# A change to a kernel

A Trainium2 kernel in raw Bass. Each change is traced through the code before it is run; then its result is given, and at the end why.

## The inputs

From the reference program:

~~~python
kernel_name = 'mk_adaln_d1_jaxref_r8_2d4b5d'
~~~

The reference program's inputs, by name, type and shape:

~~~text
L0_attn_hidden_states: float32 [4, 1024, 256]
L0_attn_w_qkv: float32 [768, 256]
L0_attn_b_qkv: float32 [768]
L0_attn_w_out: float32 [256, 256]
L0_attn_b_out: float32 [256]
L0_ffn_down_w: float32 [256, 128]
L0_ffn_down_b: float32 [128]
L0_ffn_up_w: float32 [128, 256]
L0_ffn_up_b: float32 [256]
L0_ffn_router_w: float32 [256, 8]
L0_ffn_router_b: float32 [8]
L0_ffn_shared_w1: float32 [128, 128]
L0_ffn_shared_b1: float32 [128]
L0_ffn_shared_w2: float32 [128, 128]
L0_ffn_shared_b2: float32 [128]
L0_ffn_core_w: float32 [256, 256]
L0_ffn_core_b: float32 [256]
L0_ffn_e0_w1: float32 [128, 128]
L0_ffn_e0_b1: float32 [128]
L0_ffn_e0_w2: float32 [128, 128]
L0_ffn_e0_b2: float32 [128]
L0_ffn_e1_w1: float32 [128, 256]
L0_ffn_e1_b1: float32 [256]
L0_ffn_e1_w2: float32 [256, 128]
L0_ffn_e1_b2: float32 [128]
L0_ffn_e2_w1: float32 [128, 384]
L0_ffn_e2_b1: float32 [384]
L0_ffn_e2_w2: float32 [384, 128]
L0_ffn_e2_b2: float32 [128]
L0_ffn_e3_w1: float32 [128, 512]
L0_ffn_e3_b1: float32 [512]
L0_ffn_e3_w2: float32 [512, 128]
L0_ffn_e3_b2: float32 [128]
L0_ffn_e4_w1: float32 [128, 128]
L0_ffn_e4_b1: float32 [128]
L0_ffn_e4_w2: float32 [128, 128]
L0_ffn_e4_b2: float32 [128]
L0_ffn_e5_w1: float32 [128, 256]
L0_ffn_e5_b1: float32 [256]
L0_ffn_e5_w2: float32 [256, 128]
L0_ffn_e5_b2: float32 [128]
L0_ffn_e6_w1: float32 [128, 384]
L0_ffn_e6_b1: float32 [384]
L0_ffn_e6_w2: float32 [384, 128]
L0_ffn_e6_b2: float32 [128]
L0_ffn_e7_w1: float32 [128, 512]
L0_ffn_e7_b1: float32 [512]
L0_ffn_e7_w2: float32 [512, 128]
L0_ffn_e7_b2: float32 [128]
L0_c: float32 [4, 256]
L0_wmod: float32 [256, 1536]
~~~

## The kernel

This version passes the check below. Parts that the changes do not touch are left out, as marked.

~~~python
import concourse.bass as bass
from concourse import mybir
from contextlib import ExitStack
B, S, D, L = 4, 1024, 256, 128
P = 128
DC = D // P
TB = S // P
CH = 512
HB = S // CH
NCH = B * HB
TC = CH // P
HID = [128, 256, 384, 512, 128, 256, 384, 512]
E = len(HID)
# ... lines 14 to 27 left out
AX = mybir.AxisListType.X
class Chain:
# ... lines 30 to 35 left out
    def link(self, ins):
        self.eng.wait_ge(self.sem, self.mark(ins))
    def hold(self, ins, idle):
        hold(self.eng, self.sem, self.mark(ins), idle)
def hold(eng, sem, value, idle):
    eng.wait_ge(sem, value)
    eng.sem_inc(idle, 1)
# ... lines 43 to 52 left out
def adaln_block(nc, a, out):
    ctx = ExitStack()
    attn = ExitStack()
    K = Kept()
    K.hf_dram = nc.dram_tensor("hf_dram", (NCH, P, DC, CH), fp32, kind="Internal").ap()
    K.gates_dram = nc.dram_tensor("gates_dram", (NCH, TC, E, P), fp32, kind="Internal").ap()
    K.rows_dram = nc.dram_tensor("rows_dram", (B, 4, D), fp32, kind="Internal").ap()
    with ctx, attn:
        def keep(name, shape, dt=fp32, c=ctx):
            return c.enter_context(nc.sbuf_tensor(name, shape, dt))
        K.sems = lambda *names: [ctx.enter_context(nc.semaphore(n)) for n in names]
        K.idle = {}
        for e in ("dve", "pool", "pe", "sp"):
            K.idle[e], = K.sems("idle_" + e)
        K.x_all = keep("x_all", [P, B * TB, D])
        K.w1h = keep("w1h", [P, NU, P], fp32r)
        K.w1l = keep("w1l", [P, NU, P], fp32r)
        K.w2h = keep("w2h", [P, NU, L], fp32r)
        K.w2l = keep("w2l", [P, NU, L], fp32r)
        K.downh = keep("downh", [P, DC, L], fp32r)
        K.downl = keep("downl", [P, DC, L], fp32r)
        K.coreh = keep("coreh", [P, DC, D], fp32r)
        K.corel = keep("corel", [P, DC, D], fp32r)
        K.uph = keep("uph", [P, D], fp32r)
        K.upl = keep("upl", [P, D], fp32r)
        K.b1c = keep("b1c", [P, NU])
        K.a0c = keep("a0c", [P, NU])
        K.b2c = keep("b2c", [P, GROUPS])
        K.u0 = keep("u0", [P, E, L])
        K.downbc = keep("downbc", [P, 1])
        K.ident = keep("ident", [P, P])
        K.ones2 = keep("ones2", [P, 2])
        K.g0h = keep("g0h", [P, CH], fp32r)
        K.g0l = keep("g0l", [P, CH], fp32r)
        K.negc = keep("negc", [P, E])
        K.cb = keep("cb", [P, GROUPS])
        K.call = keep("call", [P, 1])
        K.rb_bc = keep("rb_bc", [P, E])
        K.iota8 = keep("iota8", [P, E])
        K.lt = keep("lt", [P, TB, 2 * E])
        K.lo8 = K.lt[:, :, 0:E]
        K.m8 = keep("m8", [P, TB, E])
        K.ix = keep("ix", [P, TB, E], u32)
        K.ixf = keep("ixf", [P, TB, 2])
        K.d8 = keep("d8", [P, TB, E])
        K.e8 = K.d8
        K.ssum = keep("ssum", [P, TB])
        K.dp = keep("dp", [P, TB])
        K.g0 = keep("g0", [P, TB])
        K.g1 = keep("g1", [P, TB])
        K.k0 = keep("k0", [P, TB, E])
        K.k1 = K.m8
        K.gates = K.k0
        K.gt = keep("gt", [TB * E, P])
        K.Ah = keep("Ah", [P, DC, D], fp32r, attn)
        K.Al = keep("Al", [P, DC, D], fp32r, attn)
        K.Mh = keep("Mh", [P, DC, D], fp32r, attn)
        K.Ml = keep("Ml", [P, DC, D], fp32r, attn)
        K.bqk = keep("bqk", [P, DC], fp32, attn)
        K.xhat = keep("xhat", [P, TB, D], fp32, attn)
        K.halfneg = keep("halfneg", [P, TB], fp32, attn)
        K.norm = {}
# ... lines 115 to 118 left out
        K.modc = keep("modc", [P, B, 4, DC], fp32, attn)
        K.rwp = keep("rwp", [P, DC, P], fp32r, attn)
        K.rwh = keep("rwh", [P, DC, P], fp32r, attn)
        (K.b1_in, K.x0_in, K.x_in, K.rows_stored, K.xvar_ready, K.xrstd_ready, K.xshift_ready, K.xhat_ready,
         K.lt_read, K.d_ready, K.e_ready, K.gates_ready, K.gt_ps, K.gt_made, K.gt_stored,
         K.h_split, K.dn_ps, K.gf_ready, K.g_ready, K.c_ps, K.c_made) = K.sems(
            "b1_in", "x0_in", "x_in", "rows_stored", "xvar_ready", "xrstd_ready", "xshift_ready", "xhat_ready",
            "lt_read", "d_ready", "e_ready", "gates_ready", "gt_ps", "gt_made", "gt_stored",
            "h_split", "dn_ps", "gf_ready", "g_ready", "c_ps", "c_made")
# ... lines 128 to 131 left out
def aggregate(v, dc, n, lo, hi, sem):
# ... lines 133 to 135 left out
    v.tensor_scalar(n.ve[:, lo:hi], n.mv[:, lo:hi, 1], LN_EPS, None, ALU.add).then_inc(sem, 1)
def shift(v, n, lo, hi, sem):
    v.scalar_tensor_tensor(n.nmr[:, lo:hi], n.mv[:, lo:hi, 0], -1.0, n.rstd[:, lo:hi], ALU.mult, ALU.mult).then_inc(sem, 1)
def normalise(nc, n, dst, t, src, sem):
    nc.scalar.activation(dst, src, ACT.Identity, scale=n.rstd[:, t:t + 1], bias=n.nmr[:, t:t + 1]).then_inc(sem, 1)
def route(v, dve, dc, K, f, part):
    every = [P, TB, E]
    if part == 0:
        dve.wait_ge(K.lt_read, f + 2)
        dc.link(v.tensor_tensor(K.lo8, K.lt[:, :, 0:E], K.lt[:, :, E:2 * E], ALU.add))
        dc.hold(v.tensor_tensor(K.lo8, K.lo8, K.rb_bc[:].unsqueeze(1).to_broadcast(every), ALU.add), K.idle["dve"])
# ... lines 147 to 154 left out
    elif part == 1:
        dve.wait_ge(K.e_ready, f * 2 + 1)
        dc.link(v.reduce_sum(K.ssum[:], K.e8[:], AX))
        dc.link(v.reciprocal(K.ssum[:], K.ssum[:]))
        dc.link(v.tensor_tensor(K.dp[:], K.e8[:, :, 1], K.e8[:, :, 0], ALU.subtract))
        v.tensor_tensor(K.dp[:], K.dp[:], K.ssum[:], ALU.mult).then_inc(K.d_ready, 1)
# ... lines 161 to 163 left out
    else:
        dve.wait_ge(K.e_ready, f * 2 + 2)
        dc.link(v.tensor_scalar(K.g0[:], K.g1[:], 1.0, None, ALU.add))
        dc.link(v.reciprocal(K.g0[:], K.g0[:]))
        dc.link(v.tensor_tensor(K.g1[:], K.g1[:], K.g0[:], ALU.mult))
        v.tensor_tensor(K.k0[:], K.k0[:], K.g0[:].unsqueeze(2).to_broadcast(every), ALU.mult)
        dc.link(v.tensor_tensor(K.k1[:], K.k1[:], K.g1[:].unsqueeze(2).to_broadcast(every), ALU.mult))
        v.tensor_tensor(K.gates[:], K.k0[:], K.k1[:], ALU.add).then_inc(K.gates_ready, 1)
# ... lines 172 to 175 left out
def turn_gates(nc, pe, K, f, dst):
    hold(pe, K.gates_ready, f + 1, K.idle["pe"])
# ... lines 178 to 186 left out
def prepare(nc, a, K):
    setup = ExitStack()
    with setup:
# ... lines 190 to 217 left out
        with nc.Block() as block:
            @block.sync
            def _(sp):
                wm = a["wmod"].rearrange("(c p) n -> p c n", p=P)
                sp.dma_start(wqkv[:], a["w_qkv"].rearrange("(c p) i -> p c i", p=P)).then_inc(wq_in, 16)
                sp.dma_start(wmod[:, :, 0:3 * D], wm[:, :, 0:3 * D]).then_inc(wmodA_in, 16)
                sp.dma_start(K.x_all[:, 0:TB, :], a["x"][0].rearrange("(p t) d -> p t d", t=TB)).then_inc(K.x0_in, 16)
                sp.dma_start(wmod[:, :, 3 * D:6 * D], wm[:, :, 3 * D:6 * D]).then_inc(wmodB_in, 16)
                for b in range(1, B):
                    sp.dma_start(K.x_all[:, b * TB:(b + 1) * TB, :],
                                 a["x"][b].rearrange("(p t) d -> p t d", t=TB)).then_inc(K.x_in, 16)
                sp.wait_ge(grow_made, 1)
                sp.dma_start(K.rows_dram, grow[:]).then_inc(K.rows_stored, 16)
# ... lines 231 to 250 left out
            def _(act):
# ... lines 252 to 261 left out
                act.dma_start(K.b2c[:, 0:1], a["shared_b2"].rearrange("(p n) -> p n", n=1)).then_inc(K.b1_in, 16)
                act.dma_start(K.downbc[:], a["down_b"].rearrange("(p n) -> p n", n=1)).then_inc(K.b1_in, 16)
                for e in range(E):
                    n, u = HID[e] // P, FIRST_UNIT[e + 1]
                    act.dma_start(K.b1c[:, u:u + n], a[f"e{e}_b1"].rearrange("(p n) -> p n", n=n)).then_inc(K.b1_in, 16)
                    act.dma_start(K.b2c[:, e + 1:e + 2], a[f"e{e}_b2"].rearrange("(p n) -> p n", n=1)).then_inc(K.b1_in, 16)
# ... lines 268 to 271 left out
            def _(dve):
# ... lines 273 to 277 left out
                dc.link(v.tensor_scalar(sig[:], sig[:], 1.0, None, ALU.add))
                dc.link(v.reciprocal(sig[:], sig[:]))
                v.tensor_tensor(sc[:], crow[:], sig[:], ALU.mult).then_inc(sc_made, 1)
# ... lines 281 to 301 left out
                def columns_read(n, sem):
                    dve.wait_ge(sem, 1)
                    for w in (0, 1):
                        for k in range(DC):
                            src = bank[n][:, (w * DC + k) * B:(w * DC + k + 1) * B]
                            v.tensor_scalar(K.modc[:, :, 2 * n + w, k], src, float(w), None, ALU.add)
                columns_read(0, modA_ps)
                dve.wait_ge(brow_ps, 1)
                v.tensor_tensor(bvo_bc[:], bank[7][:, 0:D], bo_bc[:], ALU.add)
# ... lines 311 to 314 left out
                for e, h in enumerate(HID):
                    v.tensor_scalar(K.rb_bc[:, e:e + 1], rbraw[:, e:e + 1], -COST_LAMBDA * (2 * L * h), None, ALU.add)
# ... lines 317 to 319 left out
                v.tensor_scalar(s, src, 0.0, 2.0, ALU.is_ge, ALU.mult)
                dc.link(v.tensor_scalar(g, src, -1.0, 0.25, ALU.mult, ALU.max))
                dc.link(v.tensor_tensor(g, src, g, ALU.max))
                dc.link(v.tensor_scalar(s, s, -1.0, None, ALU.add))
                dc.link(v.tensor_tensor(g, g, s, ALU.mult))
                v.tensor_tensor(grow[:, 3, :], grow[:, 0, :], bvo_bc[0:B, :], ALU.mult)
                dve.wait_ge(rows_in, 32)
                dc.link(v.tensor_tensor(grow[:, 2, :], upb[:], coreb[:], ALU.add))
                v.tensor_tensor(grow[:, 2, :], grow[:, 2, :], grow[:, 1, :], ALU.mult).then_inc(grow_made, 1)
# ... lines 329 to 380 left out
def attention(nc, a, K, attn):
# ... lines 382 to 412 left out
    ob = [psc.enter_context(nc.psum_tensor(f"ob{k}", [P, 512], fp32)) for k in range(2)]
# ... lines 414 to 417 left out
    c_bank = ob[1][:, D:D + 2 * E].rearrange("p (e two) -> p e two", two=2)[:, :, 0]
# ... lines 419 to 464 left out
    with nc.Block() as block:
        @block.sync
        def _(sp):
            sp.wait_ge(K.rows_stored, 16)
            sp.dma_start(gv_bc[:], K.rows_dram[:, 3, :].partition_broadcast(P)).then_inc(gv_in, 16)
            sp.dma_start(ga_bc[:], K.rows_dram[:, 0, :].partition_broadcast(P)).then_inc(ga_in, 16)
            for k, piece in enumerate(pieces):
                if k >= 2:
                    sp.wait_ge(w_taken, k - 1)
                sp.dma_start(staged(k), piece[0]).then_inc(w_in[k % 2], 16)
            sp.wait_ge(stored[0], (B - 1) * 16)
            sp.wait_ge(pt_ready, B * TB - 1)
            sp.dma_start(first_h, K.hf_dram[0]).then_inc(first_h_in, 16)
        @block.gpsimd
        def _(pool):
            g = nc.gpsimd
            pc = Chain(pool, p_s)
            def split_piece(k):
# ... lines 483 to 487 left out
                if scale != 1.0:
                    pc.link(g.tensor_scalar(wtmp[:].unsqueeze(1), raw, scale, 0.0, ALU.mult, ALU.add))
                    raw = wtmp[:].unsqueeze(1)
                pc.link(g.tensor_scalar(hi, raw, 1.0, 0.0, ALU.mult, ALU.add))
                pc.link(g.tensor_tensor(lo, raw, hi.bitcast(fp32), ALU.subtract))
                if expert is not None:
                    for j in range(shape[0]):
                        u = FIRST_UNIT[expert + 1] + j
                        pc.link(g.tensor_scalar(wtmp[:], raw[:, j, :], K.a0c[:, u:u + 1], 0.0, ALU.mult, ALU.add))
                        pc.link(g.tensor_tensor(K.u0[:, expert, :], K.u0[:, expert, :], wtmp[:], ALU.add))
# ... lines 498 to 504 left out
            for b in range(B):
                pool.wait_ge(xhat_ready, (b + 1) * TB)
                rows = x_all[:, b * TB:(b + 1) * TB, :]
                g.tensor_tensor(rows, rows, gv_bc[:, b:b + 1, :].to_broadcast([P, TB, D]), ALU.add).then_inc(xp_ready, 1)
# ... lines 509 to 515 left out
        def _(dve):
            v = nc.vector
            idle = K.idle["dve"]
# ... lines 519 to 534 left out
            def row_max(b, t):
                dve.wait_ge(sc_ready, b * TB + t + 1)
                dc.link(v.reduce_max(mx[:, t:t + 1], sc[:, t % 2, :], AX))
                v.tensor_scalar(negm[:, t:t + 1], mx[:, t:t + 1], -SCORE_SCALE, None, ALU.mult).then_inc(negm_ready, 1)
            def residual(b, t, gates_too):
# ... lines 540 to 543 left out
                dc.link(v.scalar_tensor_tensor(ot[:], ob[t % 2][:, 0:D], rinv[:, t:t + 1],
                                               ga_bc[:, bass.ds(b, 1), :].rearrange("p a d -> p (a d)"), ALU.mult, ALU.mult))
                v.tensor_tensor(row(b * TB + t), ot[:], row(b * TB + t), ALU.add).then_inc(x1_ready, 1)
            def stats1(b, t):
                hold(dve, x1_ready, b * TB + t + 1, idle)
                return v.bn_stats(norm["F"].stat[:, t, :], row(b * TB + t))
            def queries_low(p, n):
                half, c = n // 2, n % 2
                cols = slice(half * CH, (half + 1) * CH)
                dve.wait_ge(qh_ready, p * 4 + n + 1)
                v.scalar_tensor_tensor(ql[:, c, cols], quad[n], bqk[:, c:c + 1], qh[:, c, cols].bitcast(fp32),
                                       ALU.add, ALU.subtract).then_inc(ql_ready, 1)
            def values_low(p, n):
                dve.wait_ge(vh_ready, p * 4 + n + 1)
                pair = slice(2 * n, 2 * n + 2)
                v.tensor_tensor(vl[:, pair, :].rearrange("p t d -> p (t d)"), vbank[n],
                                vh[:, pair, :].rearrange("p t d -> p (t d)").bitcast(fp32), ALU.subtract).then_inc(vl_ready, 1)
            def take_logits(f):
                dve.wait_ge(lt_ready, (f + 1) * HB)
                v.tensor_copy(K.lt[:].rearrange("p t e -> p (t e)"), ob[0][:, 0:TB * 2 * E]).then_inc(lt_read, 1)
            def tiles(b, routed, more):
                nP, nF = norm["P"], norm["F"]
                for t in range(TB):
                    dve.wait_ge(pth_ready, b * TB + t + 1)
                    v.tensor_tensor(pTl[:].rearrange("p t q -> p (t q)"), ptp[:],
                                    pTh[:].rearrange("p t q -> p (t q)").bitcast(fp32), ALU.subtract).then_inc(ptl_ready, 1)
                    if t + 2 < TB:
                        row_max(b, t + 2)
                    if more and t >= TB - 2:
                        split_keys(b + 1, t - TB + 2)
                    if more and t == TB - 1:
                        queries_low(b + 1, 0)
                        queries_low(b + 1, 1)
                    if not more and t == TB - 1:
                        split_ffn(b, 0)
                    if t >= 2:
                        stats1(b, t - 2)
                    if t == 1:
                        dve.wait_ge(xp_ready, b + 1)
                    if t:
                        residual(b, t - 1, routed and t - 1 == GATES_TILE)
                    if routed and t < 3:
                        route(v, dve, dc, K, b - 1, t)
                    if more and t < 4:
                        for k in (2 * t, 2 * t + 1):
                            last = v.bn_stats(nP.stat[:, k, :], row((b + 1) * TB + k))
                        if t == 3:
                            dc.hold(last, idle)
                            aggregate(v, dc, nP, 0, TB, xvar_ready)
                    if t == 4:
                        v.tensor_copy(cur[:, 1].unsqueeze(1), modc[:, bass.ds(b, 1), 2:4, :]).then_inc(cur_ready, 1)
                        if more:
                            v.tensor_copy(cur[:, 0].unsqueeze(1), modc[:, bass.ds(b + 1, 1), 0:2, :]).then_inc(cur_ready, 1)
                            dve.wait_ge(xrstd_ready, b + 2)
                            shift(v, nP, 0, TB, xshift_ready)
                    if t == 5:
                        hold(dve, x1_ready, b * TB + 5, idle)
                        aggregate(v, dc, nF, 0, TC, fvar_ready)
                    if t == 6:
                        dve.wait_ge(frstd_ready, 2 * b + 1)
                        shift(v, nF, 0, TC, fshift_ready)
                stats1(b, TB - 2)
            def boundary(f, has_last, has_next):
                p, nP, nF = f + 1, norm["P"], norm["F"]
                if not has_last:
                    v.tensor_copy(cur[:, 0], modc[:, 0, 0:2, :]).then_inc(cur_ready, 1)
                    split_keys(p, 0)
                    split_keys(p, 1)
                    queries_low(p, 0)
                    queries_low(p, 1)
                if has_last:
                    residual(f, TB - 1, False)
                    dc.hold(stats1(f, TB - 1), idle)
                    aggregate(v, dc, nF, TC, TB, fvar_ready)
                if has_next:
                    queries_low(p, 2)
                    queries_low(p, 3)
                if has_last and not has_next:
                    dve.wait_ge(first_h_in, 16)
                    dc.link(v.tensor_copy(first_high, first_h))
                    v.tensor_tensor(first_low, first_h, first_high.bitcast(fp32), ALU.subtract).then_inc(K.h_split, 1)
                if has_last:
                    dve.wait_ge(frstd_ready, 2 * f + 2)
# ... lines 627 to 638 stand in the diff
                    values_low(p, 2)
                if has_last:
                    split_ffn(f, 1)
                if has_next:
                    values_low(p, 3)
                    row_max(p, 0)
                    row_max(p, 1)
                if has_last and not has_next:
# ... lines 647 to 652 stand in the diff
                    dve.sem_inc(lt_read, 1)
                if not has_last:
                    dve.wait_ge(K.x_in, 16 * (B - 1))
                    dve.wait_ge(ga_in, 16)
            boundary(-1, False, True)
            tiles(0, False, True)
            n0 = dc.n
            with dve.Fori(0, B - 2) as f:
                dc.base, dc.n = f * DVE_LINKS_A + n0, 0
                boundary(f, True, True)
                tiles(f + 1, True, True)
                assert dc.n == DVE_LINKS_A, dc.n
            dc.base, dc.n = (B - 2) * DVE_LINKS_A + n0, 0
            boundary(B - 2, True, True)
            tiles(B - 1, True, False)
            boundary(B - 1, True, False)
        @block.scalar
        def _(act):
            sa = nc.scalar.activation
            def softmax(b, t):
                act.wait_ge(negm_ready, b * TB + t + 1)
                if t >= 2:
                    act.wait_ge(pt_ready, b * TB + t - 1)
                sa(prob[:, t % 2, :], sc[:, t % 2, :], ACT.Exp, bias=negm[:, t:t + 1], scale=SCORE_SCALE,
                   accum_out=rsum[:, t:t + 1]).then_inc(p_ready, 1)
            def ffn_stored(count):
                for half in range(HB):
                    act.wait_ge(stored[half], count * 16)
            def modulate_keys(p, half):
                if half == 0:
                    act.wait_ge(cur_ready, 2 * p + 1)
                    if not (isinstance(p, int) and p < 2):
                        ffn_stored(p - 1)
                for c in range(DC):
                    n = 2 * half + c
                    act.wait_ge(turned, p * 4 + n + 1)
                    if half:
                        act.wait_ge(ht_ready, p * 4 + c + 1)
                    sa(hfull[:, c, :], quad[n], ACT.Identity, scale=cur[:, 0, 1, c:c + 1],
                       bias=cur[:, 0, 0, c:c + 1]).then_inc(hfull_ready, 1)
            def modulate_ffn(f, half, has_next):
                if half == 0:
                    act.wait_ge(cur_ready, 2 * f + 2)
                    if has_next:
                        act.wait_ge(ht_ready, f * 4 + 8)
                    else:
                        ffn_stored(f)
                for c in range(DC):
                    n = 2 * half + c
                    act.wait_ge(fturned, f * 4 + n + 1)
                    sa(hff[half][:, c, :], quad[n], ACT.Identity, scale=cur[:, 1, 1, c:c + 1],
                       bias=cur[:, 1, 0, c:c + 1]).then_inc(hff_ready, 1)
                act.wait_ge(hff_ready, f * 4 + 2 * half + 2)
                act.dma_start(K.hf_dram[bass.ds(f * HB + half, 1)].rearrange("a p c t -> p (a c) t"), hff[half][:]).then_inc(stored[half], 16)
            def queries_high(p, n):
                half, c = n // 2, n % 2
                act.wait_ge(q_ps, p * 4 + n + 1)
                sa(qh[:, c, half * CH:(half + 1) * CH], quad[n], ACT.Identity, bias=bqk[:, c:c + 1]).then_inc(qh_ready, 1)
            def values_high(p, n):
                act.wait_ge(v_ps, p * 4 + n + 1)
                sa(vh[:, 2 * n:2 * n + 2, :].rearrange("p t d -> p (t d)"), vbank[n], ACT.Copy).then_inc(vh_ready, 1)
            def logits(f, half):
                act.wait_ge(lg_ps, f * HB + half + 1)
                if half:
                    act.wait_ge(lt_ready, f * HB + half)
                sa(lg[:], lg_bank[half][0:2 * E, :], ACT.Copy).then_inc(lg_ready, 1)
            def normalise_next(p, lo, hi):
                act.wait_ge(xshift_ready, p + 1)
                for t in range(lo, hi):
                    normalise(nc, norm["P"], xhat[:, t, :], t, row(p * TB + t), xhat_ready)
            def normalise_ffn(f, half):
                act.wait_ge(fshift_ready, 2 * f + half + 1)
                for t in range(half * TC, (half + 1) * TC):
                    normalise(nc, norm["F"], xhat[:, t, :], t, row(f * TB + t), xhatF_ready)
            def tiles(b, routed, more):
                softmax(b, 0)
                for t in range(TB):
                    act.wait_ge(pt_ready, b * TB + t + 1)
                    sa(pTh[:].rearrange("p t q -> p (t q)"), ptp[:], ACT.Copy).then_inc(pth_ready, 1)
                    if routed and t in (1, 2):
# ... lines 733 to 750 left out
            def boundary(f, has_last, has_next):
                p = f + 1
                if not has_last:
# ... lines 754 to 758 left out
                if has_next:
                    queries_high(p, 2)
                    queries_high(p, 3)
                if has_last and has_next:
                    modulate_ffn(f, 0, True)
                if has_next:
                    values_high(p, 0)
                    values_high(p, 1)
                elif has_last:
                    logits(f, 0)
                if has_last:
                    normalise_ffn(f, 1)
                if has_next:
                    values_high(p, 2)
                if has_last and has_next:
                    logits(f, 0)
                if has_last and not has_next:
                    act.wait_ge(K.dn_ps, 1)
                    sa(first_g, vbank[1], ACT.Gelu, bias=K.downbc[:]).then_inc(K.gf_ready, 1)
                if has_last:
                    modulate_ffn(f, 1, has_next)
                if has_next:
                    values_high(p, 3)
                if has_last:
# ... lines 783 to 789 left out
        def _(pe):
            mm = nc.tensor.matmul
            idle = K.idle["pe"]
# ... lines 793 to 804 left out
            def turn_ffn(f, half):
                turn(xhat[:, half * TC:(half + 1) * TC, :], half, xhatF_ready, f * TB + (half + 1) * TC, fturned)
# ... lines 807 to 812 left out
                    last.then_inc(q_ps, 1)
            def values(p, n):
                for j in range(2):
                    t = 2 * n + j
                    for k in range(DC):
                        last = matmul3(nc, vbank[n][:, j * D:(j + 1) * D], ht(k, slice(t * P, (t + 1) * P)),
                                       (K.Mh[:, k, :], K.Ml[:, k, :]), k == 0, k == DC - 1)
                last.then_inc(v_ps, 1)
            def scores(b, t):
                for half in range(HB):
                    for k in range(DC):
                        cols = slice(t * P, (t + 1) * P)
                        last = matmul3(nc, sc[:, t % 2, half * CH:(half + 1) * CH], (qh[:, k, cols], ql[:, k, cols]),
                                       ht(k, slice(half * CH, (half + 1) * CH)), k == 0, k == DC - 1)
                last.then_inc(sc_ready, 1)
            def router(f, half):
                pe.wait_ge(f_ready, f * 4 + 2 * half + 2)
                for k in range(DC):
                    mm(lg_bank[half], K.rwp[:, k, :], fh[:, k, :], start=(k == 0), stop=False)
                    last = mm(lg_bank[half], K.rwh[:, k, :], fl[:, k, :], start=False, stop=(k == DC - 1))
                last.then_inc(lg_ps, 1)
            def turn_logits(f, half):
                hold(pe, lg_ready, f * HB + half + 1, idle)
                for t in range(TC):
                    n = half * TC + t
                    last = nc.tensor.transpose(ob[0][:, n * 2 * E:(n + 1) * 2 * E], lg[:, t * P:(t + 1) * P],
                                               ident[0:2 * E, 0:2 * E])
                last.then_inc(lt_ready, 1)
            def tiles(b, routed, more):
                for t in range(TB):
                    pe.wait_ge(p_ready, b * TB + t + 1)
                    if t == 0:
                        pe.wait_ge(vl_ready, b * 4 + 4)
                    else:
                        pe.wait_ge(ptl_ready, b * TB + t)
                    for k in range(TB):
                        last = nc.tensor.transpose(ptp[:, k * P:(k + 1) * P], prob[:, t % 2, k * P:(k + 1) * P], ident[:])
                    last.then_inc(pt_ready, 1)
                    if t + 2 < TB:
                        scores(b, t + 2)
                    elif more:
                        turn_keys(b + 1, t + 2 - TB)
                    elif t == TB - 1:
                        turn_ffn(b, 0)
                    if more and t == TB - 1:
                        queries(b + 1, 0)
                    pe.wait_ge(ptl_ready, b * TB + t + 1)
                    if t >= 2:
                        pe.wait_ge(x1_ready, b * TB + t - 1)
                    if t == 0:
                        pe.wait_ge(lt_read, b + 1)
                    if routed and t == GATES_TILE:
                        turn_gates(nc, pe, K, b - 1, gt_bank)
                    for k in range(TB):
                        last = matmul3(nc, ob[t % 2][:, 0:D], (pTh[:, k, :], pTl[:, k, :]),
                                       (vh[:, k, :], vl[:, k, :]), k == 0, k == TB - 1)
                    last.then_inc(pv_ready, 1)
            def boundary(f, has_last, has_next):
                p = f + 1
                if not has_last:
                    turn_keys(p, 0)
                    turn_keys(p, 1)
                    queries(p, 0)
                if has_next:
                    queries(p, 1)
                    pe.wait_ge(ql_ready, p * 4 + 2)
                if has_last and has_next:
                    turn_ffn(f, 0)
                if has_next:
                    values(p, 0)
                    values(p, 1)
                if has_last:
                    pe.wait_ge(x1_ready, f * TB + TB)
                if has_next:
                    values(p, 2)
                if has_last:
                    router(f, 0)
                if has_next:
                    pe.wait_ge(ql_ready, p * 4 + 4)
                elif has_last:
# ... lines 893 to 904 stand in the diff
                    pe.wait_ge(vl_ready, p * 4 + 3)
                    turn_logits(f, 0)
                if has_next:
                    scores(p, 0)
                if has_last:
                    router(f, 1)
                if has_next:
                    scores(p, 1)
                if has_last:
                    turn_logits(f, 1)
            sequences(pe, boundary, tiles)
    psc.close()
def experts(nc, out, K, ctx):
    def sbt(name, shape, dt=fp32):
        return ctx.enter_context(nc.sbuf_tensor(name, shape, dt))
    x_all, b1c, b2c = K.x_all, K.b1c, K.b2c
    negc, call = K.negc, K.call
    gh = (K.g0h, sbt("g1h", [P, CH], fp32r))
    gl = (K.g0l, sbt("g1l", [P, CH], fp32r))
    h_split, dn_ps, gf_ready, g_ready = K.h_split, K.dn_ps, K.gf_ready, K.g_ready
    w1h, w1l, w2h, w2l = K.w1h, K.w1l, K.w2h, K.w2l
    NA, NPRE, NG, LAG = 6, 3, 3, 4
    assert NU % NPRE == 0 and GROUPS % NG == 0 and (HB * NU) % NA == 0
    GX_AT, GX_SPLIT_AT, H_AT, DOWN_AT, GF_AT, GF_SPLIT_AT = (11, 18), (13, 20), (7, 12), 14, 15, 17
    Y_AT, OUT_AT, OD_AT = LAG + 2, LAG + 4, LAG + 5
    hin = sbt("hin", [P, HB, DC, CH])
    hh = sbt("hh", [P, DC, CH], fp32r)
    hl = sbt("hl", [P, DC, CH], fp32r)
    gf = sbt("gf", [P, CH])
    gxf = sbt("gxf", [P, DC, CH])
    gxh = sbt("gxh", [P, DC, CH], fp32r)
    gxl = sbt("gxl", [P, DC, CH], fp32r)
    af = sbt("af", [P, NA, CH])
    ah = sbt("ah", [P, NA, CH], fp32r)
    al = sbt("al", [P, NA, CH], fp32r)
    gbc = sbt("gbc", [P, E, CH])
    y = sbt("y", [P, HB, CH])
    yh = sbt("yh", [P, CH], fp32r)
    yl = sbt("yl", [P, CH], fp32r)
    te = sbt("te", [P, NG, CH])
    od = sbt("od", [P, TC, D])
    mod_bc = sbt("mod_bc", [P, B, 2, D])
    psc = ExitStack()
    pre = psc.enter_context(nc.psum_tensor("pre", [P, NPRE, CH], fp32))
    acc = psc.enter_context(nc.psum_tensor("acc", [P, NG, CH], fp32))
    op = psc.enter_context(nc.psum_tensor("op", [P, 2, CH], fp32))
    dn = op[:, 0, :]
    gates_in = K.sems(*[f"gates_in{e}" for e in range(E)])
    (mod_in, h_in, gxf_ready, gx_ready, pre_ps, af_ready, al_ready, a_used,
     te_ready, y0_ready, add_ready, yl_ready, out_ps, od_ready, xr_ready, of_ready, sent, d2_s) = K.sems(
        "mod_in", "h_in", "gxf_ready", "gx_ready", "pre_ps", "af_ready",
        "al_ready", "a_used", "te_ready", "y0_ready", "add_ready", "yl_ready", "out_ps", "od_ready", "xr_ready", "of_ready",
        "sent", "d2_s")
    ROUTE_AT, GATES_AT = 3, 8
    gt_bank = op[0:TB * E, 1, 0:P]
    SPILLS = {g: LAST_UNIT[g] + LAG + 1 >= NU for g in range(GROUPS)}
    def slot(half, u):
        return (half * NU + u) % NA
    def chunks(eng, body):
        for half in range(HB):
            body(0, half, half > 0, True)
        with eng.Fori(1, B - 1) as b:
            for half in range(HB):
                body(b, half, True, True)
        for half in range(HB):
            body(B - 1, half, True, half < HB - 1)
    def following(b, half):
        return (b, half + 1) if half + 1 < HB else (b + 1, 0)
    def preceding(b, half):
        return (b, half - 1) if half else (b - 1, HB - 1)
    def hf_at(b, half):
        return K.hf_dram[bass.ds(b * HB + half, 1)].rearrange("a p c t -> p (a c) t")
    def gates_at(b, half, e):
        return K.gates_dram[bass.ds(b * HB + half, 1), :, e, :].rearrange("a t p -> (a t) p").partition_broadcast(P)
    def gate_rows(e):
        return gbc[:, e, :].rearrange("q (t p) -> q t p", t=TC)
    def out_at(b, half):
        o = out.rearrange("b (p h t) d -> b h p t d", h=HB, t=TC)
        return o[bass.ds(b, 1), half].rearrange("a p t d -> p (a t) d")
# ... lines 984 to 992 stand in the diff
                sp.dma_start(out_at(b, half), od[:]).then_inc(sent, 16)
            def body(b, half, prev, more):
                i = b * HB + half
                if more:
                    hold(sp, g_ready, i + 1, K.idle["sp"])
                    if prev:
                        hold(sp, gxf_ready, i * DC, K.idle["sp"])
                    sp.dma_start(hin[:, 1 - half], hf_at(*following(b, half))).then_inc(h_in, 16)
                if prev:
                    store(*preceding(b, half))
                if more:
                    if prev:
                        sp.wait_ge(K.gt_stored, 16 * B)
                    for e in range(E):
                        hold(sp, te_ready, i * E + e + 1, K.idle["sp"])
                        sp.dma_start(gate_rows(e), gates_at(*following(b, half), e)).then_inc(gates_in[e], 16)
            chunks(sp, body)
            store(B - 1, HB - 1)
            sp.wait_ge(sent, 16 * NCH)
        @block.scalar
        def _(act):
            sa = nc.scalar.activation
            def body(b, half, prev, more):
                i = b * HB + half
                for u in range(NU):
                    s = slot(half, u)
                    act.wait_ge(pre_ps, i * NU + u + 1)
                    if prev or u >= NA:
                        act.wait_ge(a_used, i * NU + u - NA + 1)
                    sa(af[:, s, :], pre[:, u % NPRE, :], ACT.Gelu, bias=b1c[:, u:u + 1])
                    sa(ah[:, s, :], pre[:, u % NPRE, :], ACT.Gelu, bias=b1c[:, u:u + 1]).then_inc(af_ready, 1)
                    if isinstance(i, int) and i == 0 and u == GATES_AT + 1:
                        act.wait_ge(K.gt_ps, B)
                        sa(K.gt[:], gt_bank, ACT.Copy).then_inc(K.gt_made, 1)
                        store_gates(act, K, B - 1)
                    if isinstance(i, int) and i == 0 and u == ROUTE_AT + 1:
                        route_exp(nc, act, K, B - 1, 0)
                        route_exp(nc, act, K, B - 1, 1)
                    if u in GX_AT:
                        c = GX_AT.index(u)
                        if c == 0:
                            act.wait_ge(h_in, (i + 1) * 16)
                        if c == 0 and prev:
                            act.wait_ge(gx_ready, i * DC)
                        sa(gxf[:, c, :], hin[:, half, c, :], ACT.Gelu).then_inc(gxf_ready, 1)
                    if u == GF_AT and more:
                        act.wait_ge(dn_ps, i + 2)
                        act.wait_ge(g_ready, i + 1)
                        sa(gf[:], dn[:], ACT.Gelu, bias=K.downbc[:]).then_inc(gf_ready, 1)
            chunks(act, body)
        @block.vector
        def _(dve):
            v = nc.vector
            dc = Chain(dve, d2_s)
# ... lines 1047 to 1053 stand in the diff
                dve.wait_ge(a_used, i * NU + LAST_UNIT[g] + 1)
                if g == 0:
                    v.tensor_scalar(y[:, half, :], acc[:, 0, :], call[:], None, ALU.add).then_inc(y0_ready, 1)
                else:
                    e = g - 1
                    dve.wait_ge(gates_in[e], (i + 1) * 16)
                    if g > NG:
                        dve.wait_ge(add_ready, i * E + g - NG)
                    elif prev:
                        dve.wait_ge(add_ready, i * E + min(g - (NG - 1), 0))
                    v.scalar_tensor_tensor(te[:, g % NG, :], acc[:, g % NG, :], negc[:, e:e + 1], gbc[:, e, :],
                                           ALU.add, ALU.mult).then_inc(te_ready, 1)
            def sum_parts(b, half):
                dve.wait_ge(add_ready, (b * HB + half + 1) * E)
                split(yh[:], yl[:], y[:, half, :], yl_ready)
            def outputs(b, half, n):
                i = b * HB + half
                dve.wait_ge(out_ps, i * 2 + n + 1)
                v.tensor_tensor(od[:, 2 * n:2 * n + 2, :].rearrange("p t d -> p t d"),
                                op[:, n, :].rearrange("p (t d) -> p t d", t=2),
                                mod_bc[:, bass.ds(b, 1), 0, :].to_broadcast([P, 2, D]), ALU.mult).then_inc(od_ready, 1)
            def body(b, half, prev, more):
                i = b * HB + half
                first = links[0] if not prev else links[0] + FIRST_LINKS + (i - 1) * DVE_LINKS_B
                dc.base, dc.n = first, 0
                for u in range(NU):
                    s = slot(half, u)
                    for g in range(GROUPS):
                        due = LAST_UNIT[g] + LAG + 1
                        if due == u:
                            group(b, half, g, prev)
                        if due - NU == u and prev:
                            group(*preceding(b, half), g)
                    dve.wait_ge(af_ready, i * NU + u + 1)
                    v.tensor_tensor(al[:, s, :], af[:, s, :], ah[:, s, :].bitcast(fp32), ALU.subtract).then_inc(al_ready, 1)
                    if not prev and u in (ROUTE_AT, ROUTE_AT + 1, ROUTE_AT + 2):
                        route(v, dve, dc, K, B - 1, u - ROUTE_AT)
# ... lines 1091 to 1097 stand in the diff
                        outputs(*preceding(b, half), 1)
                    if u in GX_SPLIT_AT:
                        c = GX_SPLIT_AT.index(u)
                        dve.wait_ge(gxf_ready, i * DC + c + 1)
                        split(gxh[:, c, :], gxl[:, c, :], gxf[:, c, :], gx_ready)
                    if u in H_AT and more:
                        c = H_AT.index(u)
                        if c == 0:
                            dve.wait_ge(h_in, (i + 2) * 16)
                        dc.link(v.tensor_copy(hh[:, c, :], hin[:, 1 - half, c, :]))
                        ins = v.tensor_tensor(hl[:, c, :], hin[:, 1 - half, c, :], hh[:, c, :].bitcast(fp32), ALU.subtract)
                        if c == DC - 1:
                            ins.then_inc(h_split, 1)
                    if u == GF_SPLIT_AT and more:
                        dve.wait_ge(gf_ready, i + 2)
                        split(gh[1 - half][:], gl[1 - half][:], gf[:], g_ready)
                assert dc.n == (DVE_LINKS_B if prev and more else FIRST_LINKS if more else dc.n), (dc.n, prev, more)
                dc.base = dc.base + dc.n
                dc.n = 0
            chunks(dve, body)
            for g in range(GROUPS):
                if SPILLS[g]:
                    group(B - 1, HB - 1, g)
            sum_parts(B - 1, HB - 1)
            dve.wait_ge(sent, 16 * (NCH - 1))
            outputs(B - 1, HB - 1, 0)
            outputs(B - 1, HB - 1, 1)
        @block.gpsimd
        def _(pool):
            g = nc.gpsimd
            pool.wait_ge(mod_in, 16)
            def add(b, half, e):
                i = b * HB + half
                if e:
                    pool.wait_ge(add_ready, i * E + e)
                else:
                    pool.wait_ge(y0_ready, i + 1)
                pool.wait_ge(te_ready, i * E + e + 1)
                g.tensor_tensor(y[:, half, :], y[:, half, :], te[:, (e + 1) % NG, :], ALU.add).then_inc(add_ready, 1)
            def rows(b, half):
                return x_all[:, bass.ds((b * HB + half) * TC, TC), :]
            def finish(b, half):
                i = b * HB + half
                hold(pool, xr_ready, i + 1, K.idle["pool"])
                hold(pool, od_ready, 2 * (i + 1), K.idle["pool"])
                g.tensor_tensor(od[:], od[:], rows(b, half), ALU.add).then_inc(of_ready, 1)
            def residual(b, half):
                g.tensor_tensor(rows(b, half), rows(b, half),
                                mod_bc[:, bass.ds(b, 1), 1, :].to_broadcast([P, TC, D]), ALU.add).then_inc(xr_ready, 1)
            def body(b, half, prev, more):
                if prev:
                    for e in range(E):
                        if SPILLS[e + 1]:
                            add(*preceding(b, half), e)
                own = [e for e in range(E) if not SPILLS[e + 1]]
                for e in own[:2]:
                    add(b, half, e)
                if prev:
                    finish(*preceding(b, half))
                residual(b, half)
                for e in own[2:]:
                    add(b, half, e)
            chunks(pool, body)
            for e in range(E):
                if SPILLS[e + 1]:
                    add(B - 1, HB - 1, e)
            finish(B - 1, HB - 1)
        @block.tensor
        def _(pe):
            mm = nc.tensor.matmul
            def second(b, half, u):
                i, g, s = b * HB + half, UNITS[u][0], slot(half, u)
                pe.wait_ge(al_ready, i * NU + u + 1)
                if u == FIRST_UNIT[g]:
                    if g > NG:
                        pe.wait_ge(te_ready, i * E + g - NG)
                    elif g == NG:
                        pe.wait_ge(y0_ready, i + 1)
                    elif prev_any(i):
                        pe.wait_ge(te_ready, i * E + g - (NG - 1))
# ... lines 1178 to 1180 left out
            def prev_any(i):
                return not (isinstance(i, int) and i == 0)
# ... lines 1183 to 1251 left out
~~~

## The check

Each version is built for the chip and then run in the instruction-level simulator with its race detector on. The run must end, and the outputs must be finite and agree with the reference within bounds. A version can fail by a data race, a semaphore race, a deadlock, NaN or inf, wrong values, a read of memory that it has not written, or a refusal by the build. The simulator fills memory that was never written with NaN and refuses most reads of bytes that still belong to an earlier tile.

## Change 1, to the kernel above

~~~diff
--- before.py
+++ after.py
@@ -627,12 +627,6 @@
                     shift(v, nF, TC, TB, fshift_ready)
                 if has_last and has_next:
                     split_ffn(f, 0)
-                if has_last and not has_next:
-                    dve.wait_ge(K.c_ps, 1)
-                    v.tensor_scalar(K.negc[:], c_bank, -1.0, None, ALU.mult)
-                    v.tensor_scalar(K.cb[:, 0:1], K.b2c[:, 0:1], 0.1, None, ALU.mult)
-                    dc.link(v.tensor_tensor(K.cb[:, 1:], c_bank, K.b2c[:, 1:], ALU.add))
-                    v.reduce_sum(K.call[:], K.cb[:], AX).then_inc(K.c_made, 1)
                 if has_next:
                     values_low(p, 0)
                     values_low(p, 1)
@@ -647,6 +641,11 @@
                     dve.wait_ge(K.gf_ready, 1)
                     dc.link(v.tensor_copy(K.g0h[:], first_g))
                     v.tensor_tensor(K.g0l[:], first_g, K.g0h[:].bitcast(fp32), ALU.subtract).then_inc(K.g_ready, 1)
+                    dve.wait_ge(K.c_ps, 1)
+                    v.tensor_scalar(K.negc[:], c_bank, -1.0, None, ALU.mult)
+                    v.tensor_scalar(K.cb[:, 0:1], K.b2c[:, 0:1], 0.1, None, ALU.mult)
+                    dc.link(v.tensor_tensor(K.cb[:, 1:], c_bank, K.b2c[:, 1:], ALU.add))
+                    v.reduce_sum(K.call[:], K.cb[:], AX).then_inc(K.c_made, 1)
                 if has_last:
                     take_logits(f)
                 else:
@@ -893,12 +892,13 @@
                     turn_logits(f, 0)
                     pe.wait_ge(K.h_split, 1)
                     down(nc, K, vbank[1], lambda k: first_high[:, k, :], lambda k: first_low[:, k, :])
+                if has_last:
+                    turn_ffn(f, 1)
+                if has_last and not has_next:
                     pe.wait_ge(w_taken, len(pieces))
                     for e in range(E):
                         last = mm(ob[1][:, D + 2 * e:D + 2 * e + 2], K.u0[:, e, :], K.ones2[:], start=True, stop=True)
                     last.then_inc(K.c_ps, 1)
-                if has_last:
-                    turn_ffn(f, 1)
                 if has_next:
                     values(p, 3)
                 if has_last and has_next:
@@ -984,9 +984,9 @@
     with nc.Block() as block:
         @block.sync
         def _(sp):
-            sp.dma_start(hin[:, 0], hf_at(0, 0)).then_inc(h_in, 16)
             for e in range(E):
                 sp.dma_start(gate_rows(e), gates_at(0, 0, e)).then_inc(gates_in[e], 16)
+            sp.dma_start(hin[:, 0], hf_at(0, 0)).then_inc(h_in, 16)
             sp.dma_start(mod_bc[:], K.rows_dram[:, 1:3, :].partition_broadcast(P)).then_inc(mod_in, 16)
             def store(b, half):
                 hold(sp, of_ready, b * HB + half + 1, K.idle["sp"])
@@ -1047,7 +1047,6 @@
             def split(hi, lo, full, sem):
                 dc.link(v.tensor_copy(hi, full))
                 v.tensor_tensor(lo, full, hi.bitcast(fp32), ALU.subtract).then_inc(sem, 1)
-            dve.wait_ge(mod_in, 16)
             links = [dc.n]
             def group(b, half, g, prev=True):
                 i = b * HB + half
@@ -1091,7 +1090,9 @@
                     if prev and u == Y_AT:
                         sum_parts(*preceding(b, half))
                     if prev and u == OD_AT:
-                        if not (isinstance(i, int) and i == 1):
+                        if isinstance(i, int) and i == 1:
+                            dve.wait_ge(mod_in, 16)
+                        else:
                             dve.wait_ge(sent, 16 * (i - 1))
                         outputs(*preceding(b, half), 0)
                     if prev and u == OD_AT + 1:
~~~

### Trace

1. Hunks in order.
 - DVE `boundary`, last call only: the `c_ps` block (reads `c_bank` in `ob[1]`; writes `K.negc`, `K.cb`, `K.call`; increments `c_made`) leaves its place after `shift`.
 - DVE: the same block reappears after the `K.g0l` split, before `take_logits(f)`.
 - PE `boundary`: `turn_ffn(f, 1)` now precedes the `w_taken` wait and the eight matmuls into `ob[1][:, D+2e:...]`.
 - Experts SP: the first `hin` load (`h_in`) moves behind the eight gate loads.
 - Experts DVE: the initial `mod_in` wait is removed.
 - Experts DVE: a `mod_in` wait appears at `i == 1`, `u == OD_AT`.

2. Could the last boundary form a cycle? f=3. The PE order is `router(3,0)`, `turn_logits(3,0)`, wait `h_split`, `down`, `turn_ffn(3,1)`, wait `w_taken`, `c_ps`, `router(3,1)`. `turn_ffn` needs `xhatF_ready`, which ACT gives in `normalise_ffn(f, 1)` after `fshift_ready`. DVE gives that through `shift(v, nF, TC, TB, fshift_ready)`, before either place of the moved block. ACT next waits `dn_ps`, from `down` ahead of `turn_ffn`, and then modulates. DVE `split_ffn(3,1)` follows, then the `gf_ready` wait, then `c_ps`. The PE needs only `w_taken` from Pool for `c_ps`, not the late DVE block. `router(3,1)` waits `f_ready`, produced before DVE reaches `c_ps`. No cycle.

3. Does a PE write now overlap the DVE read of `c_bank`? Formerly the read preceded `split_ffn(f,1)`, hence `router(f,1)`; now `router(3,1)` and `turn_logits(3,1)` may run beside it. The Trainium skill's PSUM page makes a same bank and quadrant access by PE and DVE an error even at disjoint columns. `turn_logits` writes `ob[0]`, another bank. The definition of `lg_bank` is left out, so its place must be bounded by printed use.

4. For a middle boundary the PE runs `values(p,3)`, `scores(p,0)`, `router(f,1)`, `scores(p,1)`, `turn_logits(f,1)`. `lg_bank[1]` cannot lie in `sc`: scores 0 are live and scores 1 are written before the `lg_ready` wait. It cannot lie in `ob[0]`, which holds the half-0 logits. Sizes give `sc` four banks, `ptp` two and `ob` two, all eight. The candidates are `ptp` and `ob[1]`. `vbank[3]` must be unread when `router(f,1)` starts, since `values_low(p,3)` follows `split_ffn(f,1)` on DVE and the PE has waited only `vl_ready` p*4+3. `vbank[2]` shares the bank released by that wait, before `turn_logits` writes `ob[0]`. `vbank[0]` and `vbank[1]` are written before the `x1_ready` wait, so they fit `ptp`, leaving `ob[1]` to `vbank[3]`. `lg_bank[1]` then fits `ptp`, not `ob[1]`. This is inference from use, strong but not a printed line.

5. Do the eight matmuls still have a free bank? `pe.wait_ge(x1_ready, f * TB + TB)` = 32 closes the last `residual` read of `ob[1]`. `turn_ffn` goes to its quad banks. Each `start=True` clears bits only, and each group is one matmul, so earlier columns keep their data. `K.u0` is complete at `w_taken`.

6. DVE neighbours: the block keeps its internal link, and its outputs share no bytes with the `g0l` write before or `take_logits` after. `dc.n` gains and loses one link within the same unasserted boundary, so later values agree. `negc` and `call` are read only in experts `group`. No printed line waits for `c_made`; its increment count stays one.

7. SP loads: did the `hin` load order the gate loads? There was no wait between them, and the Trainium skill's DMA page says queue order is not completion order. Can `h_in` be confused? `body(0,0)` issues the second `hin` load after the first in both versions, so that pairing is unchanged. The gate semaphores are one per expert; sequence `gates_in[e]` is 16, then 32 after `te_ready`. Destinations `gbc`, `hin`, `mod_bc` are disjoint, and SP waits on nothing among the ten loads.

8. `mod_in`: which DVE instruction reads `mod_bc`? Only `outputs`. The first call is at b=0, half=1, i=1, u=9, straight after `dve.wait_ge(mod_in, 16)`; the half-1 output at u=10 follows. In the Fori, i is symbolic and takes the `sent` wait, as before; at i=6 and 7 also. `od` is first written at i=1, so no `sent` wait is due. Pool keeps its own `pool.wait_ge(mod_in, 16)`. The load has no dependence on DVE, so no hang.

9. Forecast: no printed line yields a fault. The riskiest access is the late `c_bank` read beside `router(3,1)`; the order `router(f, 1)`, `scores(p, 1)`, `turn_logits(f, 1)` with `vl_ready` p*4+3 keeps `lg_bank[1]` out of `ob[1]`, and `pe.wait_ge(x1_ready, ...)` covers the write. A pass is expected, with a bank conflict as the residual risk.

Verdict before the run: it passes the check (chance of passing: 86 in 100).

### Result

The version failed with a semaphore race.

~~~text
SemaphoreRace: Activation (I-4281) waits for semaphore $201 h_in >= 16, which can be met by SP (I-3915) (incremented it to 16) and also by SP (I-3919) (incremented it to 32): on hardware the wait may pass after either.
~~~

## Trying a fix

ACT's first `act.wait_ge(h_in, (i + 1) * 16)`, at i = 0, waits for 16. The first `hin` load (I-3915) and the second (I-3919) each add 16. Before the second, SP only holds for `g_ready` 1, which the attention block already gave at `K.g0l`; nothing there follows the first load's completion. Change 1 set the race off by moving that load behind the gate loads, whose completions DVE awaits, and by removing the early `mod_in` wait; which of these had kept the count apart is likely but not shown. A repair can order the second increment after the first or after ACT's wait. An SP wait between them does the former without ACT. From i = 1, `g_ready` i + 1 follows DVE's wait for `h_in` (i + 1) * 16, and each second gate load follows `te_ready`.

~~~diff
--- before.py
+++ after.py
@@ -989,4 +989,5 @@
             sp.dma_start(hin[:, 0], hf_at(0, 0)).then_inc(h_in, 16)
             sp.dma_start(mod_bc[:], K.rows_dram[:, 1:3, :].partition_broadcast(P)).then_inc(mod_in, 16)
+            sp.wait_ge(h_in, 16)
             def store(b, half):
                 hold(sp, of_ready, b * HB + half + 1, K.idle["sp"])
~~~

When SP waits, only the first load can have raised `h_in`, so 16 means that load has landed. The second load is issued afterwards, and its increment can no longer stand in for the first in ACT's wait. The load waits on no other engine, so no cycle arises, and no count or space changes. The remaining risk is a later fault that this one hid, such as the delayed `mod_in` wait, whose only DVE readers still follow it. Chance of passing: 88 in 100.

The patched version passed the check.

The run confirms that SP's wait for `h_in` 16 removes the reported race; the patched version was not run on a chip. It cures the fault: the second increment now follows the first load's completion. It gives up the overlap of the two first `hin` loads and keeps every hunk of the change. It does not show which moved or removed line exposed the race. The kernel before the change lacks the same SP wait and yet passed the check; what kept its count apart was not tested.

## Why change 1 failed

The rule that decides the case is that, where two DMAs add 16 each to one semaphore and the waiting engine does not already know the first complete, an increment which a wait for at least a count did not count must be ordered after that wait, or after the increments which it did count. By the Trainium skill's DMA page, two DMAs in flight on one semaphore can fill a count before the first has landed. A chip could then let ACT read stale `hin[:, 0]` (not run).

Before the change the SP waits had the same gap; eight gate loads and `mod_bc` stood between the pair, and that distance alone is no order.

The trace in hindsight. Step 7 went wrong. It asked "Can `h_in` be confused?" and closed with "`body(0,0)` issues the second `hin` load after the first in both versions, so that pairing is unchanged." That takes issue order, and likeness to the earlier kernel, for a completion order, though the same step had just said that queue order is not completion order.

The printed code sufficed: list the waits that SP makes between the two `h_in` increments, and ask where each value is produced. The step checked the gate semaphores and destinations but never ACT's or DVE's `h_in` waits. The patched version supplies the missing wait.

Step 9 carried the error on: its "no printed line yields a fault" is false, since the two `h_in` loads, SP's hold for `g_ready` and ACT's wait are all printed.

Step 8 is wrong in one phrase: the output at `u` = 10 is `outputs(..., 1)`, the second pair of entries along `od`'s middle dimension (`2 * n:2 * n + 2` with n=1) for the preceding half, not a "half-1 output". Step 9 ranked a `c_bank` conflict as the residual risk; no run reported one.

To carry over. When two DMAs add to one semaphore and a change moves either of them or drops a wait, check that the second increment is ordered after the first DMA's completion, or after each wait that counts only the first, unless the waiting engine already knows the first complete. For the wait that is to give this order, check that its threshold was not already met earlier.
